# A change to a kernel

A Trainium2 kernel in raw Bass. Each change is traced through the code before it is run; then its result is given, and at the end why.

## The inputs

From the reference program:

~~~python
kernel_name = 'mk_macaron_d1_jaxref_r8_d4f7f5'
_drawn_inputs = setup_inputs
def setup_inputs(seed: int=0):
    np.random.seed(seed)
    _w = jnp.asarray
    def _L0_attn_setup():
        import jax, jax.numpy as jnp
        import numpy as np
        import math
        N_HEADS = 16
        def _rope_cache(seq_len, head_dim, dtype):
            half = head_dim // 2
            inv_freq = 1.0 / 10000.0 ** (jnp.arange(half, dtype=jnp.float32) / half)
            t = jnp.arange(seq_len, dtype=jnp.float32)
            freqs = jnp.einsum('t,f->tf', t, inv_freq)
            cos = jnp.repeat(jnp.cos(freqs), 2, axis=-1).astype(dtype)
            sin = jnp.repeat(jnp.sin(freqs), 2, axis=-1).astype(dtype)
            return (cos, sin)
        def _rotate_half(x):
            x1 = x[..., ::2]
            x2 = x[..., 1::2]
            return jnp.stack((-x2, x1), axis=-1).reshape(x.shape)
        key = jax.random.key(seed)
        ks = jax.random.split(key, 5)
        B, T, D = (2, 256, 256)
        s = 1.0 / math.sqrt(D)
        return {'x': jax.random.normal(ks[0], (B, T, D), dtype=jnp.float32), 'Wq': jax.random.normal(ks[1], (D, D), dtype=jnp.float32) * s, 'Wk': jax.random.normal(ks[2], (D, D), dtype=jnp.float32) * s, 'Wv': jax.random.normal(ks[3], (D, D), dtype=jnp.float32) * s, 'Wo': jax.random.normal(ks[4], (D, D), dtype=jnp.float32) * s}
    _L0_attn_in = _L0_attn_setup()
    def _L0_ffn_setup():
        import jax, jax.numpy as jnp
        import numpy as np
        HIDDEN = 256
        INTER = 704
        B, S = (2, 256)
        def _ternary(key, shape):
            return jax.random.randint(key, shape, -1, 2).astype(jnp.float32)
        key = jax.random.key(seed)
        ks = jax.random.split(key, 7)
        x = jax.random.normal(ks[0], (B, S, HIDDEN), dtype=jnp.float32)
        gate_w = _ternary(ks[1], (INTER, HIDDEN))
        up_w = _ternary(ks[2], (INTER, HIDDEN))
        down_w = _ternary(ks[3], (HIDDEN, INTER))
        gate_s = jax.random.uniform(ks[4], (INTER,), minval=0.01, maxval=0.1, dtype=jnp.float32)
        up_s = jax.random.uniform(ks[5], (INTER,), minval=0.01, maxval=0.1, dtype=jnp.float32)
        down_s = jax.random.uniform(ks[6], (HIDDEN,), minval=0.01, maxval=0.1, dtype=jnp.float32)
        return {'x': x, 'gate_w': gate_w, 'up_w': up_w, 'down_w': down_w, 'gate_s': gate_s, 'up_s': up_s, 'down_s': down_s}
    _L0_ffn_in = _L0_ffn_setup()
    _d = {'L0_attn_x': _L0_attn_in['x'], 'L0_attn_Wq': _L0_attn_in['Wq'], 'L0_attn_Wk': _L0_attn_in['Wk'], 'L0_attn_Wv': _L0_attn_in['Wv'], 'L0_attn_Wo': _L0_attn_in['Wo'], 'L0_ffn_gate_w': _L0_ffn_in['gate_w'], 'L0_ffn_up_w': _L0_ffn_in['up_w'], 'L0_ffn_down_w': _L0_ffn_in['down_w'], 'L0_ffn_gate_s': _L0_ffn_in['gate_s'], 'L0_ffn_up_s': _L0_ffn_in['up_s'], 'L0_ffn_down_s': _L0_ffn_in['down_s']}
    _x0 = _d['L0_attn_x']
    _d['L0_attn_x'] = jax.random.normal(jax.random.fold_in(jax.random.key(seed), 1), (4, 1024, 256), dtype=_x0.dtype)
    del _x0
    return _d
def setup_inputs(seed=0):
    import zlib
    import numpy as np
    out = dict(_drawn_inputs(seed))
    spreads = {}
    factors = {}
    for name, (base, spread) in spreads.items():
        noise = np.random.default_rng([zlib.crc32(name.encode()), seed]).standard_normal(out[name].shape)
        drawn = base * np.exp(spread * noise) if base else spread * noise
        out[name] = jnp.asarray(drawn.astype(out[name].dtype))
    for name, factor in factors.items():
        out[name] = (out[name] * factor).astype(out[name].dtype)
    return out
~~~

## The kernel

This version passes the check below. Parts that the changes do not touch are left out, as marked.

~~~python
from contextlib import ExitStack
import numpy as np
import concourse.bass as bass
from concourse import mybir
from concourse.alu_op_type import AluOpType as ALU
F32 = mybir.dt.float32
F32R = mybir.dt.float32r
BF16 = mybir.dt.bfloat16
I32 = mybir.dt.int32
U16 = mybir.dt.uint16
ACT = mybir.ActivationFunctionType
AX = mybir.AxisListType.X
XY = mybir.AxisListType.XY
P = 128
B, T, D = 4, 1024, 256
H, HD = 16, 16
INTER = 704
NT = B * T // P
BT = T // P
NI = 6
GUW = 2 * INTER
NG = 4
GROUPS = B * NG
EPS = 1e-5
BIG = 1e30
GU_COLS = [(0, 384), (384, 768), (768, 1152), (1152, GUW)]
DN_ROWS = [(0, 3), (3, NI)]
VW = 17 * H
QK, PTN, HSLOTS = 3, 3, 8
TURN_POOL = ()
Q_PARTS, K_PARTS = (0, 0, 1), (0, 1, 0)
def gu_part(col):
    return next(i for i, (a, z) in enumerate(GU_COLS) if a <= col < z)
def ld(gr, cc):
    return (f"dma_ld{gr % QK}{cc}", gr, cc)
def turn_of(kind, gr, c2):
    return (f"dma_{kind}{c2}", gr, c2)
def hl_by(ph, c, i):
    return ("pool_hl" if i < NI - 1 else "dve_hl", ph, c, i)
def raises(piece):
    kind, a = piece[0], piece[1:]
    if kind == "pe_warm":
        return []
    if kind == "act_id":
        return [(kind, 16)]
    if kind in INNER:
        some = INNER[kind]
        if kind == "pool_r" and a[0] not in TURN_POOL:
            some = ()
        if kind == "dve_nm" and a[1] == 0:
            some = some[1:]
        return [(s, 1) for s in some] + [(kind, 1)]
# ... lines 53 to 58 left out
EMPTIES = {"act_exp": "act_out", "act_o": "act_out", "act_v": "act_out", "act_nt": "act_out", "act_xh": "act_out", "act_qk": "act_out",
           "act_silu": "act_out", "dve_max": "dve_out", "dve_rope": "dve_out", "dve_xl": "dve_out", "dve_h": "dve_out", "dve_t2": "dve_out",
           "dve_xo": "dve_out"}
INNER = {"dve_va": ("dve_bn", "dve_ag"), "dve_nm": ("dve_mn", "dve_nh"), "pool_r": ("pool_ts", "pool_tc"), "dve_flagint": ("dve_flagsum",)}
DMAS = {"dma_ld": 4, "dma_zw": 3, "dma_nm": 2, "dma_oc": 2, "dma_on": 2, "dma_sp": 2, "dma_w2": 2}
def s_units(gr):
    out = []
    for c2 in range(2):
        for t in range(4 * c2, 4 * c2 + 4):
            for ch in range(c2 + 1):
                for u in ("a",) if ch == c2 and t % 4 < 2 else (0, 1):
                    out.append((gr, t, ch, u))
    return out
def s_width(t, ch):
    return 512 if ch < t // 4 else (t % 4 + 1) * P
def units_of(c2, j):
    return ("a",) if j - 4 * c2 > 1 else (0, 1)
def e_units(gr, c2):
    return [(gr, c2, j, u) for j in range(4 * c2 + 4) for u in units_of(c2, j)]
def e_skip(c2, j):
    return max(j - 4 * c2, 0) * P
LAG = {"PE": 200, "ACT": 190, "DVE": 150, "POOL": 120, "SP": 1900}
ENGINES = {"pe": "PE", "act": "ACT", "dve": "DVE", "pool": "POOL", "dma": "SP"}
def act_ns(n):
    return 50 + n / 1.2
def dve_ns(n):
    return 65 + n / 0.96
def pool_ns(n):
    return 90 + n * 2.37
class Timetable:
    def __init__(self):
        self.place, self.ns, self.after, self.room, self.empties, self.mode, self.bytes = {}, {}, {}, {}, {}, {}, {}
        self.slot, self.prior, self.rings = {}, {}, {}
        self.order = {e: [] for e in ("PE", "ACT", "DVE", "POOL", "SP")}
        self.bank, self.emptied, self.began = {}, {}, {}
    def add(self, place, ns, *piece, after=(), room=None, empties=(), mode="full", size=0):
        assert piece not in self.place, piece
        self.place[piece], self.ns[piece], self.after[piece] = place, ns, [x for x in after if x]
        self.room[piece], self.empties[piece], self.mode[piece], self.bytes[piece] = room, empties, mode, size
    def ring(self, name, size, item):
        had = self.rings.setdefault(name, [])
        self.slot[name, item] = len(had) % size
        self.prior[name, item] = had[-size] if len(had) >= size else None
        had.append(item)
    def settle(self):
        left, next_ones = {}, {}
        for piece, after in self.after.items():
# ... lines 106 to 111 left out
        engine = {piece: ENGINES[piece[0].partition("_")[0]] for piece in self.place}
        def offer(piece):
            ready[engine[piece]].append((self.place[piece], number[piece], piece))
        for piece in self.place:
            if not left[piece]:
                offer(piece)
        by_place = sorted((x for x in self.place if engine[x] == "PE"), key=lambda x: self.place[x])
        ends, free = [], dict.fromkeys(self.order, 0.0)
        holders, drain, mode, dma_free, now = [None] * 8, [None] * 8, ["full"], 0.0, 0.0
        def rooms(piece):
            want = self.room[piece]
            if want is None or want[0] == "with":
                return ()
            open_ = [b for b in range(8) if holders[b] is None]
            if len(open_) < want[0]:
                return None
            lone = [b for b in open_ if b - 1 not in open_ and b + 1 not in open_]
            return tuple((lone + [b for b in open_ if b not in lone])[:want[0]])
        def choose(e):
            if e != "PE":
                if not ready[e]:
                    return None
                item = min(ready[e])
                ready[e].remove(item)
                return item[2], ()
            best = None
            held = {kind: sum(h is not None and h[0] == kind for h in holders) for kind in QUOTA}
            first = next((x for x in by_place if x not in self.began), by_place[-1])
            for item in ready[e]:
                if item[0] > self.place[first] + WINDOW or held.get(item[2][0], 0) + 2 > QUOTA.get(item[2][0], 9):
                    continue
                kind = item[2][0]
                cost = item[0] + (0 if self.mode[item[2]] == mode[0] else MODE_PLACE) - URGE.get(kind, (0,) * 9)[held.get(kind, 0)]
                if best is None or (cost, item) < best[:2]:
                    got = rooms(item[2])
                    if got is not None:
                        best = (cost, item, got)
            if best is None:
                return None
            ready[e].remove(best[1])
            return best[1][2], best[2]
        todo, spent, warms = len(self.place), [], 0
        def warm():
            last = sum(min(z, now) - max(a, now - WARM_SPAN) for a, z in spent if z > now - WARM_SPAN)
            open_ = [b for b in range(8) if holders[b] is None]
            if ("act_id",) not in warmed or not open_ or last >= WARM_SHARE * WARM_SPAN or not ready_later():
                return None
            b = open_[-1]
            piece = ("pe_warm", warms)
            self.ns[piece], self.mode[piece], self.room[piece], self.empties[piece] = (430 if now < WARM_COLD else 220), mode[0], None, ()
            self.place[piece], self.after[piece] = 0, [("act_id",)]
            number[piece], engine[piece] = len(number), "PE"
            self.bank[piece], self.emptied[piece] = (b,), [drain[b]] if drain[b] else []
            return piece
        def ready_later():
            return any(x not in self.began for x in by_place[-1:])
        warmed = set()
        while todo or ends:
            over = sorted(x for x in ends if x[0] <= now)
            ends = [x for x in ends if x[0] > now]
            for _, _, piece in over:
                if piece == ("act_id",):
                    warmed.add(piece)
                for use in self.empties[piece]:
                    for b in self.bank[use]:
                        holders[b], drain[b] = None, piece
                for x in next_ones.get(piece, ()):
                    left[x] -= 1
                    if not left[x]:
                        offer(x)
            for e in self.order:
                while free[e] <= now:
                    got = choose(e)
                    if got is None and e == "PE":
                        piece = warm()
                        if piece:
                            warms += 1
                            free[e] = now + self.ns[piece]
                            spent.append((now, free[e]))
                            self.order[e].append(piece)
                            self.began[piece] = now
                            break
                    if got is None:
                        break
                    piece, banks = got
                    ns = self.ns[piece]
                    if e == "PE":
                        if self.room[piece] and self.room[piece][0] == "with":
                            self.bank[piece] = self.bank[self.room[piece][1]]
                        elif banks:
                            self.bank[piece] = banks
                            self.emptied[piece] = [drain[b] for b in banks if drain[b]]
                            for b in banks:
                                holders[b] = piece
                            if self.room[piece] == (2,):
                                for hh, b in enumerate(banks):
                                    self.bank[piece + (hh,)] = (b,)
                        if self.mode[piece] != mode[0]:
                            ns += MODE_NS[mode[0], self.mode[piece]]
                            mode[0] = self.mode[piece]
                        ns += WAIT_NS * (len({engine[x] for x in self.emptied.get(piece, ())}) - 1 > 0)
                    free[e] = now + ns
                    if e == "PE":
                        spent[:] = [x for x in spent if x[1] > now - WARM_SPAN] + [(now, now + self.ns[piece] * BUSY[self.mode[piece]])]
                    end = free[e] + LAG[e]
                    if e == "SP":
                        dma_free = max(dma_free, free[e]) + self.bytes[piece] / DMA_RATE
                        end = dma_free + LAG[e]
                    self.order[e].append(piece)
                    self.began[piece] = now
                    ends.append((end, number[piece], piece))
                    todo -= 1
            later = [free[e] for e in self.order if free[e] > now and (ready[e] or e == "PE" and todo)] + [x[0] for x in ends]
            if todo and free["PE"] <= now:
                later.append(now + 100)
            if not later:
                assert not todo, [(p, [x for x in self.after[p] if x not in self.began]) for p in self.place if p not in self.began][:12]
                break
            now = min(later)
        self.length = now
MODE_PLACE, WAIT_NS, DMA_RATE, WINDOW = 1.14, 80, 200.0, 56.5
MODE_NS = {("full", "half"): 190, ("col", "half"): 110, ("half", "full"): 30, ("half", "col"): 30, ("full", "col"): 60, ("col", "full"): 60}
AHEAD = 4.3
WARM_SPAN, WARM_SHARE, WARM_COLD = 2700.0, 0.59, 10000.0
BUSY = {"full": 0.92, "half": 0.8, "col": 1.0}
URGE = {"pe_s": (12, 12, 12, 12, 4, 0, 0), "pe_st": (12, 12, 8, 8, 0, 0, 0)}
QUOTA = {"pe_s": 5, "pe_st": 5}
def x_ready(who, c):
    if who == "f1":
        return [("dma_x00",), ("dma_x02",)] if c == 0 else [(f"dma_x{c}",)]
    if who == "a":
        return [("pool_x", 1, c, 0), ("pool_x", 1, c, 1)]
    return [("dve_xo", c // 2, 2 * (c % 2)), ("dve_xo", c // 2, 2 * (c % 2) + 1)]
def x_users(who, c):
    if who == "a":
        return [("pe_qk", c // 2, c % 2, w, ab) for w in range(2) for ab in range(2)] + [("pe_v", c // 2, c % 2, 3)]
    return [("pe_u", int(who[1]), c, NI - 1)]
def pt_slot_of(c2, j):
    if c2 == 0:
        return (0, 1, 2, 1)[j], (0, 0, 0, 384)[j]
    return (3, 4, 5, 6, 7, 8, 9, 8)[j], (0, 0, 0, 0, 0, 0, 0, 384)[j]
PT_USES = 10
def pt_before(gr, c2, j):
    n = PT_USES * gr + pt_slot_of(c2, j)[0] - PTN
    if n < 0:
        return None
    g, s = divmod(n, PT_USES)
    return ("pe_pv", g, 0 if s < 3 else 1, (0, 1, 1, 0, 0, 1, 1, 2, 3, 3)[s])
def timetable():
    p = Timetable()
    add = p.add
    F = 16.4
    f1 = [12 + F * c + (8 if c else 0) for c in range(9)]
    G = 27.5
    at0 = f1[8] + 4
    A = [at0 + G * gr for gr in range(GROUPS + 2)]
    f2 = [A[GROUPS] + 2 + F * c for c in range(9)]
    def loads():
        n = 0
        for name, size in (("x00", 0.26), ("x02", 0.26), ("rg0", 0.4), ("rg1", 0.4), ("rg2", 0.4), ("rg3", 0.26), ("gs", 0), ("us", 0),
                           ("rd0", 0.4), ("rd1", 0.4), ("x1", 0.5), ("ds", 0.13), ("x2", 0.5), ("rq", 0.8), ("ro", 0.26), ("x3", 0.5),
                           ("mk", 0.2), ("cos", 0.5), ("sin", 0.5), ("x4", 0.5), ("x5", 0.5), ("x6", 0.5), ("x7", 0.5)):
            add(-100 + n, 600, "dma_" + name, size=size * 0.6e6)
            n += 1
            if name == "x1":
                for m in range(6):
                    add(-100 + n, 600, f"dma_wc{m}", after=[(f"dma_rg{m}" if m < 4 else f"dma_rd{m - 4}",)], size=0.24e6)
                    n += 1
        add(-101, 100, "act_id")
    def x_pass(who, c, at):
        p.ring(*(("XA", 1) if (who, c // 2) == ("a", 0) else ("X", 2)), (who, c))
# ... lines 283 to 289 left out
        for kt in range(2):
            add(at + 4, 400, "pe_xT", who, c, kt, after=[("act_xn", who, c), ("act_id",)] + (x_users(*x) if x else []), room=(1,))
            add(at + 5, act_ns(512), "act_xh", who, c, kt, after=[("pe_xT", who, c, kt)] + (x_users(*x) if x else []))
            add(at + 5, dve_ns(512), "dve_xl", who, c, kt, after=[("act_xh", who, c, kt)], empties=[("pe_xT", who, c, kt)])
    def x_in(who, c):
        return [(s, who, c, kt) for kt in range(2) for s in ("act_xh", "dve_xl")]
# ... lines 296 to 308 left out
    def consts():
        add(-100, 200, "pool_const")
        add(-10, 2600, "pool_v1", 0)
    def ffn(ph, c, at):
        who, last = f"f{ph}", []
        def wcopy(col):
            return [(f"dma_wc{gu_part(col)}",)] if ph == 1 else []
        for i in range(NI):
# ... lines 317 to 321 left out
            room = [("pe_dn", ph, h[1], 1, 1)] if h else [("pe_st", GROUPS - 2, 1, 7, "a")] if ph == 2 else []
            first = [("pe_st", GROUPS - 1, 1, 7, "a")] + [("act_exp", GROUPS - 1, 1, 7, "a", hh) for hh in range(2)] if ph == 2 and c == 0 else []
            room += first + ([("dve_h",) + g] if g else [])
            if i < NI - 1:
# ... lines 326 to 333 left out
            add(key + 3, pool_ns(512) if i < NI - 1 else dve_ns(512), *hl_by(ph, c, i), after=[("act_hh", ph, c, i)])
            last += [("act_hh", ph, c, i), hl_by(ph, c, i)]
        w = [("pe_branch",)] if ph == 1 else [("dma_w2",)]
        for pr in range(2):
            key = at + F + 1.5 + 5 * pr
            add(key, 1320, "pe_dn", ph, c, pr, 0, after=last + w + [("dma_wc4",), ("dma_wc5",)], room=(1,))
            add(key + 1, 1320, "pe_dn", ph, c, pr, 1, after=[("pe_dn", ph, c, pr, 0)], room=("with", ("pe_dn", ph, c, pr, 0)))
            p.ring("T2" + who, 2, (ph, c, pr))
# ... lines 342 to 350 left out
    def qkv(b, cc, at, z):
# ... lines 352 to 354 left out
        for w in range(2):
# ... lines 356 to 359 left out
            banks_of = [("pe_qk", b, cc, w, ab) for ab in range(2)]
            free = [("act_zh",) + was, ("pool_zl",) + was] if was else split
            if b in TURN_POOL:
                for ab in range(2):
                    add(key(2 * w + ab), act_ns(512), "act_qk", b, cc, w, ab, after=banks_of[ab:ab + 1] + free, empties=banks_of[ab:ab + 1])
                turned = [("act_qk", b, cc, w, ab) for ab in range(2)]
            else:
                add(key(2 * w + 1), 4 * dve_ns(512), "dve_rope", b, cc, w, after=banks_of + free + [("dma_cos",), ("dma_sin",)], empties=banks_of)
                turned = [("dve_rope", b, cc, w)]
            add(key(2 * w + 1.3), (6 if b in TURN_POOL else 2) * pool_ns(512), "pool_r", b, cc, w, after=turned + [("dma_cos",), ("dma_sin",)])
# ... lines 370 to 379 left out
    def buffers(k):
        add(A[0] - 5, 1200, f"dma_on{k}", after=split if k == 0 else ffn1_end)
    def bring(gr):
        b = gr // NG
        for cc in range(2):
            room = [("pe_st", gr - QK, 1, 7, "a")] if gr >= QK else split if gr == 0 else ffn1_end
            add(A[gr] - 2 * G + 10 * cc, 2400, *ld(gr, cc), after=[("dma_zw", b, cc, 0), ("dma_zw", b, cc, 1)] + room, size=0.79e6)
    def maxima(gr, at, z):
# ... lines 388 to 390 left out
        for c2 in range(2):
            drained = []
            for unit, n in zip(units, cost):
                _, t, ch, u = unit
                if t // 4 != c2:
                    continue
                key = at + (z - at) * done / sum(cost) - AHEAD
                done += n
                wide = max(s_width(t, ch), 256)
                mask = 0 if ch < c2 else (2 if u == "a" else 1) * 85
                add(key, mask + (2 if u == "a" else 1) * (wide * 0.443 + 40), "pe_s", *unit, after=[ld(gr, ch), ld(gr, c2), ("act_mk",)],
                    room=(2,), mode="half")
                for hh in range(2):
                    add(key + 0.5, dve_ns(s_width(t, ch) * (2 if u == "a" else 1)), "dve_max", *unit, hh,
                        after=[("pe_s",) + unit] + ([("dve_nm", gr - 2, 1)] if gr >= 2 else []),
                        empties=[("pe_s",) + unit + (hh,)])
                    drained.append(("dve_max",) + unit + (hh,))
            key = at + (z - at) * done / sum(cost) - 0.3
            n = 2 * gr + c2
            add(key, 350 + 150 * c2, "dve_nm", gr, c2, after=drained + ([("pe_nT", gr - 2, c2)] if gr >= 2 else []))
            add(key, 120, "pe_nT", gr, c2, after=[("dve_nm", gr, c2)], room=(1,))
            was = (gr - 1, c2)
            add(key, act_ns(P) + 20, "act_nt", gr, c2, after=[("pe_nT", gr, c2)] + ([turn_of("nw", *was)] if gr else []), empties=[("pe_nT", gr, c2)])
            add(key, 600, *turn_of("nw", gr, c2), after=[("act_nt", gr, c2)] + ([turn_of("nm", *was)] if gr else []))
            add(key, 1200, *turn_of("nm", gr, c2), after=[turn_of("nw", gr, c2)] + ([("pe_st", gr - QK, 1, 7, "a")] if gr >= QK else []))
    def heads(gr, at, z):
        b, g = divmod(gr, NG)
        units = [x for c2 in range(2) for x in e_units(gr, c2)]
        cost = [max(512 - e_skip(c2, j), 200) * (4 if u == "a" else 2) for _, c2, j, u in units]
        done = 0
        for unit, n in zip(units, cost):
            _, c2, j, u = unit
            skip = e_skip(c2, j)
            key = at + (z - at) * done / sum(cost)
            done += n
            was = pt_before(gr, c2, j)
            add(key, (2 if u == "a" else 1) * (max(512 - skip, 256) * 0.443 + 40), "pe_st", *unit,
                after=([was] if was else ffn1_end) + [ld(gr, c2), ld(gr, j // 4), turn_of("nm", gr, c2), (f"dma_on{gr % QK}",)],
                room=(2,), mode="half")
            for hh in range(2):
                add(key + 0.3, act_ns((512 - skip) * (2 if u == "a" else 1)), "act_exp", *unit, hh,
                    after=[("pe_st",) + unit] + ([was] if was else ffn1_end),
                    empties=[("pe_st",) + unit + (hh,)])
            if u != 0:
                done_by = [("act_exp", gr, c2, j, u2, hh) for u2 in units_of(c2, j) for hh in range(2)]
                if j >= 4 * c2:
                    add(key + 1, 640, "pool_mask", gr, c2, j, after=done_by)
                    done_by.append(("pool_mask", gr, c2, j))
                if j % 2 == 0:
                    before = done_by
                else:
                    w = sum({0: 865, 128: 652, 256: 438, 384: 250}[e_skip(c2, i)] for i in (j - 1, j))
                    first = j == 1
                    add(key + 2.2, w, "pe_pv", gr, c2, j // 2, after=before + done_by + ([] if first else [("pe_pv", gr, c2, j // 2 - 1)])
                        + [("act_v", b, x, pr) for x in range(c2 + 1) for pr in range(2)],
                        room=(1,) if first else ("with", ("pe_pv", gr, c2, 0)), mode="col")
            if (j, u) == (4 * c2 + 3, "a"):
                n = 2 * gr + c2
                was = (gr - 1, c2)
                add(key + 2.4, act_ns(512), "act_o", gr, c2, after=[("pe_pv", gr, c2, 2 * c2 + 1)] + ([turn_of("ow", *was)] if gr else ffn1_end),
                    empties=[("pe_pv", gr, c2, 0)])
                add(key + 2.5, 600, *turn_of("ow", gr, c2), after=[("act_o", gr, c2)] + ([turn_of("oc", *was)] if gr else []), size=2.6e5)
                add(key + 2.6, 600, *turn_of("rs", gr, c2), after=[turn_of("ow", gr, c2)])
                add(key + 2.6, 280, "dve_rc", gr, c2, after=[turn_of("rs", gr, c2)] + ([turn_of("rw", *was)] if gr else []))
                add(key + 2.6, 600, *turn_of("rw", gr, c2), after=[("dve_rc", gr, c2)] + ([turn_of("oc", *was)] if gr else []))
                free = [("pe_o", b - 1, 4 * c2 + i) for i in range(4)] if b else []
                add(key + 2.6, 1200, *turn_of("oc", gr, c2), after=[turn_of("ow", gr, c2), turn_of("rw", gr, c2)] + free, size=2.6e5)
                if g % 2:
                    gp = g // 2
                    add(key + 6, pool_ns(512), "pool_on", b, gp, c2, after=[turn_of("oc", gr - 1, c2), turn_of("oc", gr, c2)])
                    add(key + 7, act_ns(512), "act_lh", b, gp, c2, after=[("pool_on", b, gp, c2)])
                    add(key + 7, pool_ns(512), "pool_ll", b, gp, c2, after=[("act_lh", b, gp, c2)])
    def oproj(b, c2, at, z):
        ready = [(s, b, gp, c2) for gp in range(2) for s in ("act_lh", "pool_ll")] + [("act_wh", "o"), ("pool_wl", "o")]
        for i in range(4):
            t = 4 * c2 + i
            key = at + (z - at) * i / 4
            add(key, 715, "pe_o", b, t, after=ready + ([("pe_o", b, t - 1)] if t % 2 else []), room=("with", ("pe_o", b, t - 1)) if t % 2 else (1,))
            if t % 2:
                add(key + 1, dve_ns(512), "dve_xo", b, t // 2, after=[("pe_o", b, t)], empties=[("pe_o", b, t - 1)])
    loads()
    consts()
# ... lines 473 to 506 left out
    def __init__(self, name, sems, done):
        self.name, self.sems, self.done, self.met, self.eng = name, sems, done, {}, None
    def wait_ge(self, sem, *step):
        value = self.done[(sem,) + step]
        sem = EMPTIES.get(sem, sem)
        if self.met.get(sem, 0) < value:
            self.met[sem] = value
            self.eng.wait_ge(self.sems[sem], value)
def macaron(nc, x_in, wgu, wd, wqkv, wo, gsc, usc, dsc, ident_in, cos_in, sin_in, mask_in, out):
    ctx = ExitStack()
    with ctx:
        cursor = [16512]
        def place(name, shape, dt=F32, at=None):
            size = int(np.prod(shape[1:])) * (2 if dt == BF16 else 4)
            off = cursor[0] if at is None else at
            t = nc.alloc_sbuf_tensor_at(name, list(shape), dt, offset=off)
            assert off + size <= 229344, (name, off + size)
            if at is None:
                cursor[0] = (off + size + 31) // 32 * 32
            return t
        def lay(at, *items):
            made = []
            for name, shape, dt in items:
                made.append(place(name, shape, dt, at=at))
                at += (int(np.prod(shape[1:])) * (2 if dt == BF16 else 4) + 31) // 32 * 32
            return made, at
        psum = ctx.enter_context(nc.psum_tensor("psum", [P, 8, 512], F32))
        X = place("X", [P, NT, D])
        IDT = place("IDT", [P, P])
        COS = place("COS", [P, T])
        SIN = place("SIN", [P, T])
        DS = place("DS", [P, D])
        GS = place("GS", [P, NI])
        US = place("US", [P, NI])
        EB = place("EB", [P, 2, P], BF16)
        MB = place("MB", [P, P + 64], BF16)
        CST = place("CST", [P, 8])
        NH, ONE, FS = CST[:, 0:4], CST[:, 4:5], CST[0:1, 5:6]
        FL = place("FL", [P, 16])
        FLAG = place("FLAG", [1, 2], I32)
        ST, MV = ([place(f"{n}{i}", [P, 4, s]) for i in range(2)] for n, s in (("ST", 6), ("MV", 2)))
        ROW = place("ROW", [P, 2, 3, 4])
        VE, RS, NB = ([ROW[:, i, n, :] for i in range(2)] for n in range(3))
        NP = [place(f"NP{i}", [P, 2, BT, 4]) for i in range(2)]
        NM = [place(f"NM{i}", [P, 2, 2, 2, 2, 4], F32R) for i in range(2)]
        NMT = [place(f"NMT{i}", [32, P], F32R) for i in range(2)]
        SU, RC = ([place(f"{n}{i}", [P, 16]) for i in range(2)] for n in ("SU", "RC"))
        ONES = place("ONES", [2, 32], F32R)
        WOH = place("WOH", [P, 2, D], F32R)
        WOL = place("WOL", [P, 2, D], F32R)
        XN = place("XN", [P, 4, D])
        XH = [place(f"XH{i}", [P, 2, 512], F32R) for i in range(2)]
        XL = [place(f"XL{i}", [P, 2, 512], F32R) for i in range(2)]
        w2 = cursor[0]
        WQH = place("WQH", [P, 2, 768], F32R)
        WQL = place("WQL", [P, 2, 768], F32R)
        raw = cursor[0]
        TR = place("TR", [P, 4, 512])
        ZH = place("ZH", [P, 2, 512], F32R)
        ZL = place("ZL", [P, 2, 512], F32R)
        V0 = place("V0", [P, BT * VW + 16])
        qk0 = cursor[0]
        Q = [place("Q0", [P, 2, T], F32R)]
        K = [place("K0", [P, 2, T], F32R)]
        zone = cursor[0]
        at = zone
# ... lines 573 to 576 left out
        PT, at = lay(at, *((f"PT{i}", [P, 2048], F32) for i in range(PTN)))
        (V1,), at = lay(at, ("V1", [P, BT * VW + 16], F32))
        V = [V0, V1]
        OS, at = lay(at, *((f"OS{i}", [P, 512], F32) for i in range(2)))
        oc_at = at
        OC, at = lay(oc_at, *((f"{n}{i}", [P, 512], F32) for i in range(4) for n in ("OC", "SC")))
        OP, _ = lay(oc_at, *((f"{n}{i}", [P, 512], F32R) for i in range(4) for n in ("OL", "OH")))
# ... lines 584 to 600 left out
        (RG,), at = lay(raw, ("RG", [P, 2, GUW], F32))
        (RD, RQ, RO, MK), at = lay(qk0, ("RD", [P, NI, D], F32), ("RQ", [P, 2, 768], F32), ("RO", [P, 2, D], F32), ("MK", [P, 448], F32))
        ZD = nc.dram_tensor("zd", (B, 2, 3, 2, 8, H, T), F32, kind="Internal").ap()
        NMD = nc.dram_tensor("nmd", (2, 32, P), F32, kind="Internal").ap()
        OD = nc.dram_tensor("od", (2, P, 512), F32, kind="Internal").ap()
        RD_ = nc.dram_tensor("rd_", (2, 4, 512), F32, kind="Internal").ap()
        WGD = nc.dram_tensor("wgd", (P, 2, GUW), F32, kind="Internal").ap()
        WDD = nc.dram_tensor("wdd", (P, NI, D), F32, kind="Internal").ap()
        def f32(ap):
            return ap.bitcast(F32)
# ... lines 611 to 613 left out
        dn_src = wd.rearrange("(k p) n -> p k n", p=P)
        plan = timetable()
        slot, prior, emptied = plan.slot, plan.prior, plan.emptied
        done, count, sems = {}, {}, {}
        for name in ("PE", "ACT", "DVE", "POOL", "SP"):
            for piece in plan.order[name]:
                for signal, by in raises(piece):
                    sem = EMPTIES.get(signal, signal)
                    if sem not in sems:
                        sems[sem] = ctx.enter_context(nc.semaphore(sem))
                    count[sem] = count.get(sem, 0) + by
                    done[(signal,) + piece[1:]] = count[sem]
        pe, act, dve, pool, sp = (Engine(n, sems, done) for n in ("PE", "ACT", "DVE", "POOL", "SP"))
        S = sems | {signal: sems[sem] for signal, sem in EMPTIES.items() if sem in sems}
        def bank(*use):
            return psum[:, plan.bank[use][0], :]
        def pair(*use):
            return bank(*use).rearrange("p (a n) -> p a n", a=2)
        def x_ring(who, c):
            return "XA" if (who, c // 2) == ("a", 0) else "X"
        def x_slot(who, c):
            return 2 if x_ring(who, c) == "XA" else slot["X", (who, c)]
        def tile_of(who, c, i):
            return 4 * c + i
        def wait_weights(e):
            for n in ("q", "o"):
                e.wait_ge("pool_wl", n)
            e.wait_ge("act_mk")
            for n in range(6):
                e.wait_ge("dve_flag", n)
                e.wait_ge(f"dma_wc{n}")
        def wait_ffn1(e):
            e.wait_ge("pe_u", 1, 7, NI - 1)
            e.wait_ge("pe_dn", 1, 7, 1, 1)
            for pr in range(2):
                e.wait_ge("pool_x", 1, 7, pr)
            e.wait_ge("dma_sp")
        def wait_qk_buffer(e, gr):
            if gr >= QK:
                e.wait_ge("pe_st", gr - QK, 1, 7, "a")
            elif gr:
                wait_ffn1(e)
            else:
                wait_weights(e)
        def wait_x_rows(e, who, c):
            was = prior[x_ring(who, c), (who, c)]
            if was:
                for piece in x_users(*was):
                    e.wait_ge(*piece)
        def wait_x_in(e, who, c, kt):
            e.wait_ge("act_xh", who, c, kt)
            e.wait_ge("dve_xl", who, c, kt)
        def wait_gu_weights(e, ph, col):
            if ph == 2:
                e.wait_ge("dma_w2")
            else:
                e.wait_ge(f"dma_wc{gu_part(col)}")
        def h_lanes(i):
            return (slice(0, P), slice(0, P)) if i < NI - 1 else (slice(0, 64), slice(64, P))
        def pt_view(gr, c2, j):
            s, off = pt_slot_of(c2, j)
            w = 512 - e_skip(c2, j)
            return PT[(PT_USES * gr + s) % PTN][:, 4 * off:4 * off + 4 * w].rearrange("p (h n) -> p h n", h=4)
        def shift_parts(gr, c2, part):
            return NM[gr % 2][:, c2, :, part, :, :].rearrange("p a b t -> p t a b")
        def tensor_program(e, todo, general):
            tn = nc.tensor
            def take(piece):
                for was in sorted(emptied.get(piece, ()), key=lambda was: -done[was]):
                    e.wait_ge(*was)
            def three(dst, terms, last):
                for m, (x, w) in enumerate(terms):
                    ins = tn.matmul(dst, x, w, start=(m == 0), stop=(m == len(terms) - 1))
                ins.then_inc(S[last], 1)
            for piece in todo:
                kind, a = piece[0], piece[1:]
                if kind == "pe_warm":
                    e.wait_ge("act_id")
                    take(piece)
                    tn.matmul(bank(*piece)[:, 0:P], IDT[:, :], IDT[:, :], start=True, stop=True)
                elif kind == "pe_xT":
                    who, c, kt = a
                    e.wait_ge("act_id")
                    e.wait_ge("act_xn", who, c)
                    take(piece)
                    for i in range(4):
                        ins = tn.transpose(bank(*piece)[:, i * P:(i + 1) * P], XN[:, i, kt * P:(kt + 1) * P], IDT[:, :])
                    ins.then_inc(S["pe_xT"], 1)
                elif kind in ("pe_g", "pe_u"):
                    ph, c, i = a
                    who = f"f{ph}"
                    k = x_slot(who, c)
                    col = 2 * P * i + (P if kind == "pe_u" and i < NI - 1 else 0)
                    wait_gu_weights(e, ph, col)
                    take(piece)
                    for kt in range(2):
                        wait_x_in(e, who, c, kt)
                        w = WG[ph][:, kt, col:col + P]
                        for m, part in enumerate((XH, XL)):
                            x = part[k][:, kt, :]
                            ins = tn.matmul(bank(*piece), f32(w) if general else w, f32(x) if general else x,
                                            start=(kt + m == 0), stop=(kt + m == 2))
                    ins.then_inc(S[kind], 1)
                elif kind == "pe_flag":
                    e.wait_ge("dve_flags")
                    e.wait_ge("pool_const")
                    take(piece)
                    tn.matmul(bank(*piece)[0:1, 0:6], ONE, FL[:, 8:14], start=True, stop=True).then_inc(S["pe_flag"], 1)
                elif kind == "pe_dn":
                    ph, c, pr, tt = a
                    if tt == 0:
                        take(piece)
                    dst, rows = bank(*piece)[:, tt * D:(tt + 1) * D], slice((2 * pr + tt) * P, (2 * pr + tt + 1) * P)
                    terms = []
                    for i in range(NI):
# ... lines 729 to 737 left out
                    for n, (part, i) in enumerate(terms):
                        h, w = part[:, rows], WD[ph][:, i, :]
                        ins = tn.matmul(dst, f32(h) if general else h, f32(w) if general else w, start=(n == 0), stop=(n == len(terms) - 1))
                    ins.then_inc(S["pe_dn"], 1)
                elif kind == "pe_qk":
                    b, cc, w, ab = a
                    c = 2 * b + cc
                    k, cols = x_slot("a", c), slice((2 * w + ab) * P, (2 * w + ab + 1) * P)
                    e.wait_ge("act_wh", "q")
                    e.wait_ge("pool_wl", "q")
# ... lines 748 to 751 left out
                elif kind == "pe_v":
                    b, cc, i = a
                    c = 2 * b + cc
                    k, rows = x_slot("a", c), slice(i * P, (i + 1) * P)
                    e.wait_ge("act_wh", "q")
                    e.wait_ge("pool_wl", "q")
# ... lines 758 to 763 left out
                elif kind == "pe_s":
# ... lines 765 to 772 left out
                    for m, p in enumerate((0, 1) if u == "a" else (u,)):
                        for hh in range(2):
                            dst = pair(*piece, hh)[:, p, :] if u == "a" else bank(*piece, hh)[:, 0:w]
                            r = slice(64 * hh, 64 * hh + 48)
                            ins = tn.matmul(dst, Q[k][r, p, t * P:(t + 1) * P], K[k][r, p, ch * 512:ch * 512 + w], start=(m == 0), stop=not diag)
                    for half in range(2 if diag else 0):
                        for hh in range(2):
                            r = slice(64 * hh, 64 * hh + 64)
                            m = MB[r, half * P:half * P + P - 64 * half]
                            if u == "a":
                                dst = pair(*piece, hh)[:, :, o + 64 * half:o + P]
                                m = m.unsqueeze(1).broadcast_to([64, 2, P - 64 * half])
                            else:
                                dst = bank(*piece, hh)[:, o + 64 * half:o + P]
                            ins = tn.matmul(dst, EB[r, half, :], m, start=False, stop=(half == 1))
                    ins.then_inc(S["pe_s"], 1)
                elif kind == "pe_nT":
# ... lines 790 to 792 left out
                    src = f32(NM[gr % 2][:, c2, :, :, :, :]).rearrange("p a b c t -> p (a b c t)")
                    tn.transpose(bank(*piece)[0:32, 0:P], src, IDT[:, :]).then_inc(S["pe_nT"], 1)
                elif kind == "pe_st":
                    gr, c2, j, u = a
                    k, skip = gr % QK, e_skip(c2, j)
                    base = min(skip, 256)
                    e.wait_ge(f"dma_on{k}")
# ... lines 800 to 803 left out
                    for p in ((0, 1) if u == "a" else (u,)):
                        for hh in range(2):
                            r = slice(64 * hh, 64 * hh + 50)
                            dst = pair(*piece, hh)[:, p, :] if u == "a" else bank(*piece, hh)[:, base:512]
                            ins = tn.matmul(dst, K[k][r, p, j * P:(j + 1) * P], Q[k][r, p, 512 * c2 + base:512 * c2 + 512], start=True, stop=True)
                    ins.then_inc(S["pe_st"], 1)
                elif kind == "pe_pv":
# ... lines 811 to 814 left out
                    for j in (2 * jj, 2 * jj + 1):
                        skip = e_skip(c2, j)
                        if j >= 4 * c2:
                            e.wait_ge("pool_mask", gr, c2, j)
# ... lines 819 to 822 left out
                        for h in (3, 2, 1, 0):
                            col = VW * j + 17 * (4 * g + h)
                            ins = tn.matmul(bank(*piece)[32 * h:32 * h + 32, skip:512], V[b % 2][:, col:col + 32], pt_view(gr, c2, j)[:, h, :],
                                            start=(j == 0), stop=(j == 4 * c2 + 3))
                    ins.then_inc(S["pe_pv"], 1)
                elif kind == "pe_o":
                    b, t = a
                    c2, rows = t // 4, slice(t % 4 * P, (t % 4 + 1) * P)
                    e.wait_ge("act_wh", "o")
                    e.wait_ge("pool_wl", "o")
# ... lines 833 to 841 left out
        def scalar_program(e):
            sc = nc.scalar
            for piece in plan.order["ACT"]:
                kind, a = piece[0], piece[1:]
                if kind == "act_id":
                    sc.dma_start(IDT[:, :], ident_in).then_inc(S["act_id"], 16)
                elif kind == "act_wh":
                    n = a[0]
# ... lines 850 to 922 left out
                elif kind == "act_exp":
                    gr, c2, j, u, hh = a
                    skip = e_skip(c2, j)
                    was = pt_before(gr, c2, j)
                    e.wait_ge("pe_st", gr, c2, j, u)
# ... lines 928 to 949 left out
        def vector_program(e):
            ve = nc.vector
            for piece in plan.order["DVE"]:
                kind, a = piece[0], piece[1:]
                if kind == "dve_va":
# ... lines 955 to 980 left out
                elif kind == "dve_flag":
                    n = a[0]
                    e.wait_ge(f"dma_rg{n}" if n < 4 else f"dma_rd{n - 4}")
                    words = RG[:, :, slice(*GU_COLS[n])] if n < 4 else RD[:, slice(*DN_ROWS[n - 4]), :]
                    low = words.bitcast(U16).rearrange("p a (n s) -> p a n s", s=2)[:, :, :, 0]
                    ve.tensor_reduce(out=FL[:, n:n + 1], in_=low, axis=XY, op=ALU.max).then_inc(S["dve_flag"], 1)
# ... lines 987 to 1026 left out
                elif kind == "dve_rope":
                    b, cc, w = a
                    was = prior["T", a]
                    n = slice(512 * cc, 512 * cc + 512)
                    e.wait_ge("dma_cos")
                    e.wait_ge("dma_sin")
# ... lines 1033 to 1043 left out
                elif kind == "dve_max":
# ... lines 1045 to 1052 left out
                    else:
                        acc, src = acc[:, 2 * hh + u:2 * hh + u + 1], bank("pe_s", *a)[:, 0:n]
                    ve.tensor_reduce(out=acc, in_=src, axis=AX, op=ALU.max, negate=True).then_inc(S["dve_max"], 1)
                elif kind == "dve_nm":
                    gr, c2 = a
                    t = slice(4 * c2, 4 * c2 + 4)
                    np_ = NP[gr % 2]
                    for unit in s_units(gr):
# ... lines 1061 to 1083 left out
        def gpsimd_program(e):
            gp_ = nc.gpsimd
            for piece in plan.order["POOL"]:
                kind, a = piece[0], piece[1:]
                if kind == "pool_const":
# ... lines 1089 to 1119 left out
                elif kind == "pool_r":
                    b, cc, w = a
                    n = slice(512 * cc, 512 * cc + 512)
                    if b in TURN_POOL:
                        for ab in range(2):
# ... lines 1125 to 1162 left out
        def sync_program(e):
            sy = nc.sync
            for piece in plan.order["SP"]:
                kind, a = piece[0], piece[1:]
                sem, name = S[kind], kind[4:]
# ... lines 1168 to 1170 left out
                elif name[:2] == "rg":
                    cols = slice(*GU_COLS[int(name[2])])
                    sy.dma_start(RG[:, :, cols], gu_src[:, :, cols]).then_inc(sem, 16)
                elif name[:2] == "rd":
                    rows = slice(*DN_ROWS[int(name[2])])
                    sy.dma_start(RD[:, rows, :], dn_src[:, rows, :]).then_inc(sem, 16)
                elif name == "rq":
# ... lines 1178 to 1195 left out
                elif name[:2] == "wc":
                    n = int(name[2])
                    e.wait_ge(f"dma_rg{n}" if n < 4 else f"dma_rd{n - 4}")
                    if n < 4:
                        cols = slice(*GU_COLS[n])
                        sy.dma_start(f32(WG[1][:, :, cols]), RG[:, :, cols]).then_inc(sem, 16)
                    else:
                        rows = slice(*DN_ROWS[n - 4])
                        sy.dma_start(f32(WD[1][:, rows, :]), RD[:, rows, :]).then_inc(sem, 16)
                elif name == "w2":
# ... lines 1206 to 1274 left out
                elif name[:2] == "oc":
# ... lines 1276 to 1284 left out
                    src = OD[c2].rearrange("(h r) q -> h r q", h=4)
                    r = slice(64 * (g % 2), 64 * (g % 2) + 64)
                    sy.dma_start(oc[r, :], src[:, 0:HD, :]).then_inc(sem, 16)
                    sy.dma_start(sc_[r, :], RD_[c2].unsqueeze(1).broadcast_to([4, HD, 512])).then_inc(sem, 16)
                elif name == "out":
# ... lines 1290 to 1292 left out
                    sy.dma_start(xdst[:, t:t + 2, :], X[:, t:t + 2, :]).then_inc(sem, 16)
            e.wait_ge(*[x for x in plan.order["SP"] if x[0] == "dma_out"][-1])
        block = ctx.enter_context(nc.Block())
        @block.sync
        def _(eng):
            sp.eng = eng
            sync_program(sp)
        @block.gpsimd
        def _(eng):
            pool.eng = eng
            gpsimd_program(pool)
        @block.scalar
        def _(eng):
            act.eng = eng
            scalar_program(act)
        @block.vector
        def _(eng):
            dve.eng = eng
            vector_program(dve)
        @block.tensor
        def _(eng):
            pe.eng = eng
            todo = plan.order["PE"]
            cut = todo.index(("pe_branch",))
            tensor_program(pe, todo[:cut], True)
            pe.wait_ge("dve_flagint")
            flag = nc.tensor.alloc_register("general")
# ... lines 1320 to 1326 left out
def rope_tables():
    half = HD // 2
    inv = (np.float32(1.0) / np.power(np.float32(10000.0), np.arange(half, dtype=np.float32) / np.float32(half)))
    fr = np.arange(T, dtype=np.float32)[:, None] * inv.astype(np.float32)[None, :]
    c, s = np.cos(fr).astype(np.float32), np.sin(fr).astype(np.float32)
    return np.repeat(c.T, H, axis=0), np.repeat(s.T, H, axis=0)
def kernel(**inputs):
# ... lines 1334 to 1375 left out
    args = [nc.dram_tensor(n, v.shape, mybir.dt.from_np(v.dtype), kind="ExternalInput").ap() for n, v in arrays.items()]
    out = nc.dram_tensor("out", (B, T, D), F32, kind="ExternalOutput").ap()
# ... lines 1378 to 1381 left out
~~~

## The check

Each version is built for the chip and then run in the instruction-level simulator with its race detector on. The run must end, and the outputs must be finite and agree with the reference within bounds. A version can fail by a data race, a semaphore race, a deadlock, NaN or inf, wrong values, a read of memory that it has not written, or a refusal by the build. The simulator fills memory that was never written with NaN and refuses most reads of bytes that still belong to an earlier tile.

## Change 1, to the kernel above

~~~diff
--- before.py
+++ after.py
@@ -690,7 +690,8 @@
                 if kind == "pe_warm":
                     e.wait_ge("act_id")
                     take(piece)
-                    tn.matmul(bank(*piece)[:, 0:P], IDT[:, :], IDT[:, :], start=True, stop=True)
+                    r = slice(0, 64) if plan.mode[piece] == "half" else slice(0, P)
+                    tn.matmul(bank(*piece)[:, 0:P], IDT[r, :], IDT[r, :], start=True, stop=True)
                 elif kind == "pe_xT":
                     who, c, kt = a
                     e.wait_ge("act_id")
~~~

### Trace

1. The diff has one hunk, in `tensor_program` under `pe_warm`. It adds `r`, which is `slice(0, 64)` where `plan.mode[piece] == "half"` and `slice(0, P)` otherwise. Both `IDT` operands become `IDT[r, :]`. The destination `bank(*piece)[:, 0:P]`, the waits and the missing increment stay. It touches IDT, one open PSUM bank per warm, and the PE row group used.

2. Does `plan.mode[piece]` exist for a warm? `warm()` assigns `self.ns[piece], self.mode[piece], self.room[piece], self.empties[piece] = (...), mode[0], None, ()`. The value is "full", "half" or "col". The later `r` assignments in `pe_s` and `pe_st` are set before use in their own branches. No KeyError and no stale name.

3. Are the shapes legal? In half mode the stationary and moving operands are both [64, 128] fp32 from partition 0, and the output is [128, 128], 512 bytes per partition in one bank. The contraction is 64 on both sides. `start=True` covers all four quadrants, as before. The values are 1 on the first 64 diagonal entries and 0 elsewhere, which are finite.

4. Is IDT written first? `act_id` loads all of IDT with a count of 16, and the warm does `e.wait_ge("act_id")`. Rows 0 to 63 are a subset of that load. Closed by that wait.

5. Can a warm destroy live data? `b = open_[-1]` comes from banks with `holders[b] is None`, and `self.emptied[piece]` holds `drain[b]`, on which `take(piece)` waits. The reader of the old contents has finished. The next owner begins with `start=True` in the printed matmuls, or is a transpose. The values left by a warm are never consumed.

6. Does the row extent matter to order? The old warm used rows 0 to 127, overlapping every row tile. The new half warm uses rows 0 to 63 only. In `pe_s`, `r = slice(64 * hh, 64 * hh + 48)`, and in `pe_st`, `slice(64 * hh, 64 * hh + 50)`; so hh=0 is the low row tile and hh=1 the high one. Each writes its own bank, `bank(*piece, hh)`. The Trainium skill states that different row tiles may not access one PSUM bank at the same time, and software must synchronise them.

7. Can a warm's bank become the hh=1 bank? A warm sets no `holders[b]` and leaves `drain[b]` alone. Take open banks 2 and 3: `open_[-1]` is 3, so the warm writes bank 3 from the low row tile. A `pe_s` or `pe_st` becoming ready gets `rooms` = (2, 3), and `self.bank[piece + (hh,)]` gives hh=0 bank 2 and hh=1 bank 3. The high row tile then writes bank 3. With open banks 2 and 5, both lone, the result is (2, 5) with the warm in 5, the same clash.

8. Does a semaphore separate them? The warm has no `then_inc`, and `raises` returns `[]` for it. The next piece waits on `emptied`, which names the old drain. That drain was already waited for by the warm, and `Engine.wait_ge` skips a value already met. Other input waits do not prove that the warm completed. No semaphore orders the pair.

9. Does queue order cover it? The instructions run warm (low rows), hh=0 (low rows, bank 2), hh=1 (high rows, bank 3). The skill says that matmuls start and complete in program order, yet it also measures collisions between different row tiles on one bank. The hh=0 matmul shares the warm's rows and stands between them, which narrows the overlap without being a synchronisation. Whether the detector treats PE order as sufficient here is not shown.

10. Do half warms arise? A warm is issued when nothing is selectable, a bank is open and the busy share is below 0.59. `mode[0]` remains "half" after a `pe_s` or `pe_st`, and attention covers 16 groups. The quota of 5 stops either kind at four or five banks held, so idle moments with open banks are plausible. The exact list cannot be formed by hand.

11. What about other successors? `pe_nT`, and `pe_pv` with its 128-row operands, span all rows and overlap the warm's tile. Two half warms share one row tile. An hh=0 matmul in the warm's bank also shares its tile. Only hh=1 is exposed.

12. Weighing: operands, IDT data, semaphore counts and values hold. The one fault found is the unsynchronised pair, low-row warm and high-row hh=1 matmul in one bank, once covered by full-row overlap. It depends on the generated schedule and on the detector tracking row tiles. The forecast leans towards a PSUM bank conflict, with substantial room for a pass.

Verdict before the run: it fails with a data race (chance of passing: 46 in 100).

### Result

The version failed with a data race.

~~~text
PsumBankConflict: PSUM bank conflict (core 0): PE WRITE(psum) and the earlier PE WRITE(psum) both use PSUM bank 5, partitions 0-31, and nothing orders them: the earlier instruction is PE instruction #1258 and engine PE is only synchronized with PE instructions through #1254. PSUM collision: two Tensor Engine matmuls from different row tiles (stationary operands at SBUF partitions 0 and 64, tiling mode 64x128) write the same PSUM bank quadrant (partitions 0-127 and 0-127) without ordering. The PE array runs different row tiles of one tiling mode concurrently; on trn2 this is NRT error 1004 (PSUM_COLLISION) at 4 or more fp32 columns per matmul and silently wrong sums at 1-2 columns.
Prior Instruction I-8618 :  PE Matmult out=[dt.float32@psum_set+2560:[[4096, 128], [1, 128]]] in=[dt.float32@IDT_50_set:[[128, 64], [1, 128]], dt.float32@IDT_50_set:[[128, 64], [1, 128]]] start_tensor_calc=True stop_tensor_calc=True tile_size=(64, 128) tile_position=(0, 0) 
Current Instruction I-8621 :  PE Matmult out=[dt.float32@psum_set+2560:[[4096, 128], [1, 512]]] in=[dt.float32r@Q0_90_set+131584:[[2048, 50], [1, 512]], dt.float32r@K0_91_set+131584:[[2048, 50], [1, 128]]] start_tensor_calc=True stop_tensor_calc=True tile_size=(64, 128) tile_position=(64, 0)  update:S[pe_st]++1
~~~

## Trying a fix

Steps 6 to 8 found this: #1258 (I-8618) is the `IDT` warm at partition 0, and I-8621 is the `pe_st` write at partition 64, both in bank 5 (2560 / 512). A repair must put each half warm on its bank's next owner's row tile, which the finished plan gives.

~~~diff
--- before.py
+++ after.py
@@ -691,5 +691,9 @@
                     e.wait_ge("act_id")
                     take(piece)
-                    r = slice(0, 64) if plan.mode[piece] == "half" else slice(0, P)
+                    own = plan.bank[piece][0]
+                    later = plan.order["PE"][plan.order["PE"].index(piece) + 1:]
+                    use = next((x for x in later if x[0] != "pe_warm" and own in plan.bank.get(x, ())), piece)
+                    low = 64 * (own in plan.bank[use][1:])
+                    r = slice(low, low + 64) if plan.mode[piece] == "half" else slice(0, P)
                     tn.matmul(bank(*piece)[:, 0:P], IDT[r, :], IDT[r, :], start=True, stop=True)
                 elif kind == "pe_xT":
~~~

Every half warm before one owner now chooses that owner's tile: rows 64 to 127 for its second bank, rows 0 to 63 otherwise. A one-bank owner likely spans all rows, and previous owners are drained through `take`. Either diagonal block of `IDT` is loaded and finite, and no schedule, count or space changes. The remaining risk is a left-out PE piece with an unusual bank record or row tile, which leaves a pass likely. Chance of passing: 88 in 100.

The patched version passed the check.

The run confirms that choosing the row tile from the bank's next owner cures the fault in the simulator; the patched version was not run on a chip. It adds no wait and keeps every half warm at 64 rows. "A repair must put each half warm on its bank's next owner's row tile" is too strong: a semaphore wait on the warm would also order the pair. That one-bank owners "likely" span all rows rests partly on left-out lines.

## Why change 1 failed

The deciding rule stands in the message and in the Trainium skill's PSUM page: different row tiles of one tiling mode may not write one bank × quadrant at the same time, and software has to order them. Before the change, the warm's full-row `IDT[:, :]` operands kept it from being a separate row tile beside hh=1, so the missing semaphore did no harm. A chip is exposed too, though this exact pair, with an hh=0 matmul between, was not run on one.

The trace in hindsight. The forecast was right, and steps 6 to 8 decided it. The result settles the doubt in step 9, whether PE order suffices for the detector: it does not across row tiles of one tiling mode that write the same bank quadrant. It also settles step 10, which rested on plausibility: a half-mode warm does occur before a `pe_st` in its bank. Step 11's restriction to hh=1 fits the reported tile, and the patched version, which moves only the warms placed before such a matmul, passes.

To carry over. When a change narrows the contraction rows of a matmul, check whether another matmul, before or after it, writes the same PSUM bank and quadrant from a different row tile with no wait that orders the two. Full-row operands may have been the only thing keeping the two from being concurrent row tiles.
